# A change to a kernel

A Trainium2 kernel in raw Bass for eight cores. Each change is traced through the code before it is run; then its result is given, and at the end why.

## The inputs

From the reference program:

~~~python
kernel_name = 'mk_macaron_d1_jaxref_1024_d0da2c'
~~~

The reference program's inputs, by name, type and shape, before any split over the cores:

~~~text
L0_attn_hidden_states: float32 [8, 4096, 1024]
L0_attn_w_q: float32 [1024, 1024]
L0_attn_w_k: float32 [1024, 1024]
L0_attn_w_v: float32 [1024, 1024]
L0_attn_w_o: float32 [1024, 1024]
L0_attn_gate: float32 [1]
L0_attn_memory: float32 [1024, 1024]
L0_attn_memory_norm: float32 [1024]
L0_ffn_cn_w1: float32 [1024, 1024]
L0_ffn_cn_b1: float32 [1024]
L0_ffn_cn_w2: float32 [1024, 512]
L0_ffn_cn_b2: float32 [512]
L0_ffn_cn_w3: float32 [512, 256]
L0_ffn_cn_b3: float32 [256]
L0_ffn_cn_w4: float32 [256, 1]
L0_ffn_cn_b4: float32 [1]
L0_ffn_gc_w1: float32 [1024, 512]
L0_ffn_gc_b1: float32 [512]
L0_ffn_gc_w2: float32 [512, 256]
L0_ffn_gc_b2: float32 [256]
L0_ffn_gc_w3: float32 [256, 1]
L0_ffn_gc_b3: float32 [1]
L0_ffn_adaptive_range: float32 [1]
~~~

## The kernel

This version passes the check below. Parts that the changes do not touch are left out, as marked.

~~~python
import numpy as np
from contextlib import ExitStack
import concourse.bass as bass
import concourse.mybir as mybir
from concourse.bass_utils import run_bass_kernel_spmd
F32 = mybir.dt.float32
BF16 = mybir.dt.bfloat16
AF = mybir.ActivationFunctionType
ALU = mybir.AluOpType
AX = mybir.AxisListType
D = 1024
SEQ = 4096
DT = 8
T = 512
NB = SEQ // T
NTT = 4
LN_EPS = 1e-5
# ... lines 18 to 35 stand in the diff
    return "QK", QK_ORDER[n // 16][n % 16 // 8], n // 16, n % 8
# ... lines 37 to 45 left out
    def up(self, key, by=1):
        self.n += by
        self.counts[key] = self.n
        return self.sem, by
    def at(self, key):
        if self.final:
            return self.sem, self.counts[key]
        return self.sem, self.counts.get(key, 1)
# ... lines 54 to 64 left out
    def at(self, key):
        if self.final:
            return self.slots[key]
        return self.slots.get(key, (0, 0))
# ... lines 69 to 72 left out
def emit(plan, final):
# ... lines 74 to 76 left out
    def din(name, shape):
        return nc.dram_tensor(name, shape, F32, kind="ExternalInput").ap()
# ... lines 79 to 92 left out
    xn2_d = nc.dram_tensor("xn2_d", [NB, 128, DT, T], BF16, kind="Internal").ap()
    xn3_d = nc.dram_tensor("xn3_d", [NB, 128, DT, T], BF16, kind="Internal").ap()
    x1_d = nc.dram_tensor("x1_d", [SEQ, D], F32, kind="Internal").ap()
    x2_d = nc.dram_tensor("x2_d", [SEQ, D], F32, kind="Internal").ap()
    top = [1152]
    def sb(name, shape, dt, off=None):
        n = int(np.prod(shape[1:])) * (4 if dt == F32 else 2)
        if off is None:
            off = top[0]
            top[0] += -(-n // 32) * 32
        return nc.alloc_sbuf_tensor_at(name, shape, dt, offset=off), off
    w1, _ = sb("w1", [128, DT, D], BF16)
    w2, _ = sb("w2", [128, DT, 512], BF16)
    w3, _ = sb("w3", [128, 4, 256], BF16)
    w4r, _ = sb("w4r", [128, 2, 128], BF16)
    gw3r, _ = sb("gw3r", [128, 2, 128], BF16)
    wq_sb, xa = sb("wq_sb", [128, DT, D], BF16)
    wk_sb, _ = sb("wk_sb", [128, DT, D], BF16)
    wvo, _ = sb("wvo", [128, DT, D], BF16)
    wmo, xa3 = sb("wmo", [128, DT, D], BF16)
    spill, _ = sb("spill", [128, 2, DT, T], BF16, xa)
    x0_ring, _ = sb("x0_ring", [128, 8, D], F32, xa + 16384)
    wv_st, _ = sb("wv_st", [128, DT, D], BF16, xa)
    wo_st, _ = sb("wo_st", [128, DT, D], BF16, xa + 16384)
    mem_st, _ = sb("mem_st", [128, DT, D], BF16, xa)
    gw1a, _ = sb("gw1a", [128, DT, 512], BF16, xa3)
    gw2a, _ = sb("gw2a", [128, 4, 256], BF16, xa3 + 8192)
    gw1c, _ = sb("gw1c", [128, DT, 512], BF16, xa + 16384)
    gw2c, _ = sb("gw2c", [128, 4, 256], BF16, xa + 16384 + 8192)
    s_f, sf = sb("s_f", [128, DT, D], F32)
    s_bf, sbf = sb("s_bf", [128, DT, D], BF16)
    u_a, _ = sb("u_a", [128, 2, DT, T], BF16, sf)
    v_a, _ = sb("v_a", [128, 2, DT, T], BF16, sf + 16384)
    u_c, _ = sb("u_c", [128, 2, DT, T], BF16, sf)
    v_c, _ = sb("v_c", [128, 2, DT, T], BF16, sf + 16384)
    p1_a, _ = sb("p1_a", [128, DT, T], BF16, sbf)
    h1_a, _ = sb("h1_a", [128, DT, T], BF16, sbf + 8192)
    p1_c, _ = sb("p1_c", [128, DT, T], BF16, sbf)
    h1_c, _ = sb("h1_c", [128, DT, T], BF16, sbf + 8192)
    xt, _ = sb("xt", [128, 2, DT, T], BF16)
    xr, _ = sb("xr", [128, 4, D], F32)
    xtok, _ = sb("xtok", [128, NTT, D], BF16)
    r0 = top[0]
    top[0] += 40960
# ... lines 137 to 152 stand in the diff
    stage3, _ = sb("stage3", [128, DT, T], BF16, r0 + 16384)
    sq, _ = sb("sq", [128, DT, T], BF16, r0 + 24576)
    a_t, _ = sb("a_t", [128, 1280], BF16, r0 + 32768)
    ebuf, _ = sb("ebuf", [128, 2, T], BF16, r0 + 36864)
    den_sb, _ = sb("den_sb", [128, T], F32, r0 + 36864)
    zmn, _ = sb("zmn", [128, DT, 128], BF16, r0 + 38912)
    dtr, _ = sb("dtr", [128, NTT, 32], F32, r0 + 35328)
    A_OFF = [0, 512, 896, 1152]
    idb, _ = sb("idb", [128, 128], BF16)
    mask, _ = sb("mask", [128, T], BF16)
    onesz, _ = sb("onesz", [128, 128], BF16)
    pack, _ = sb("pack", [128, P_N], F32)
    ones32, _ = sb("ones32", [128, 128], F32, r0 + 24576)
    iota_a, _ = sb("iota_a", [128, 128], F32, r0 + 28672)
    iota_b, _ = sb("iota_b", [128, 128], F32, r0 + 29696)
    half, _ = sb("half", [128, 2], F32)
    misc, _ = sb("misc", [128, 16], F32)
# ... lines 170 to 174 left out
    bnq, _ = sb("bnq", [128, 2, NTT, 4, 6], F32)
    mv, _ = sb("mv", [128, 2, NTT, 2], F32)
    st_r, _ = sb("st_r", [128, 32], F32)
    st_nm, _ = sb("st_nm", [128, 32], F32)
    st_nmr, _ = sb("st_nmr", [128, 32], F32)
    st_hr, _ = sb("st_hr", [128, 32], F32)
    st_ir, _ = sb("st_ir", [128, 32], F32, r0 + 24064)
    st_q, _ = sb("st_q", [128, 32], F32, r0 + 24192)
    st_mup, _ = sb("st_mup", [128, 32], F32, r0 + 24320)
    tmp, _ = sb("tmp", [128, 12, 4], F32)
    qsum, _ = sb("qsum", [128, NTT, 4], F32)
    ck, _ = sb("ck", [128, 3, NTT], F32, r0 + 24448)
# ... lines 187 to 196 stand in the diff
    ps = nc.alloc_psum_tensor("ps", [128, 8, 512], F32)
    def sem(name):
        return st.enter_context(nc.semaphore(name))
    def sig(name):
        return Signal(sem(name), plan.setdefault(name, {}), final)
    bank_full = [sem(f"bank_full{i}") for i in range(8)]
    bank_free = [sem(f"bank_free{i}") for i in range(8)]
    banks = Banks(plan.setdefault("banks", {}), final)
    const_ld = sig("const_ld")
    x0_ld = [sig(f"x0_ld{i}") for i in range(8)]
    xr_ld = [sig(f"xr_ld{i}") for i in range(4)]
    xr_st = [sig(f"xr_st{i}") for i in range(4)]
    xt_ld = [sig(f"xt_ld{i}") for i in range(2)]
    spill_st = [sig(f"spill_st{i}") for i in range(2)]
    xn_st = sig("xn_st")
    w1_ld = sig("w1_ld")
# ... lines 213 to 222 left out
    bn_ok = sig("bn_ok")
# ... lines 224 to 229 left out
    turn_ok = sig("turn_ok")
    h1_ok = sig("h1_ok")
# ... lines 232 to 237 stand in the diff
    den_ok = sig("den_ok")
    dtr_ok = sig("dtr_ok")
# ... lines 240 to 245 stand in the diff
        return "ABC".index(ph) * 32 + tile
    def pair(x, p):
        return x[:, 2 * p:2 * p + 2, :]
    def full_at(key):
        bk, use = banks.at(key)
        return bank_full[bk], use + 1
    def freed_at(key):
        bk, use = banks.at(key)
        return bank_free[bk], use + 1
    def tensor_program(te):
# ... lines 256 to 260 left out
        def transposes(ph, b):
            for bk2 in range(4):
                bk = take(("T", ph, b, bk2))
                dst = ps[:, bk, :].bitcast(BF16)
                for half_ in range(2):
                    dt = 2 * bk2 + half_
                    for tt in range(NTT):
                        if bk2 == 0 and half_ == 0:
                            te.wait_ge(*xn_ok.at((ph, b, tt)))
                        i = te.transpose(out=dst[:, half_ * T + tt * 128:half_ * T + tt * 128 + 128],
                                         in_=xtok[:, tt, dt * 128:(dt + 1) * 128],
                                         identity=idb[:, :])
                i.then_inc(bank_full[bk], 1)
        def xt_ready(ph, b):
            if ph == "A" and b < 2:
                te.wait_ge(*freed_at(("T", "P", b, 1)))
                te.wait_ge(*freed_at(("T", "P", b, 3)))
# ... lines 278 to 301 stand in the diff
            if ph == "A" and b == 0 and k == 0:
# ... lines 303 to 352 left out
        def fold_group(which, g):
            src = wv_st if which == "v" else mem_st
            if g == 0:
                te.wait_ge(*(wv_ld if which == "v" else mem_ld).at("ld"))
            dt, eh = g // 2, g % 2
            bk = take(("F", which, g))
            for ct in range(DT):
                i = te.matmul(out=ps[:, bk, :], lhsT=src[:, ct, dt * 128:(dt + 1) * 128],
                              rhs=wo_st[:, ct, eh * T:(eh + 1) * T],
                              start=(ct == 0), stop=(ct == DT - 1))
            i.then_inc(bank_full[bk], 1)
        def value_group(b, g):
            tt, eh = g // 2, g % 2
            if g == 0:
                te.wait_ge(*xt_ld[b % 2].at(("B", b)))
                if b == 0:
                    te.wait_ge(*freed_at(("F", "v", 14)))
                    te.wait_ge(*freed_at(("F", "v", 15)))
            bk = take(("VO", b, g))
            for dt in range(DT):
                i = te.matmul(out=ps[:, bk, :], lhsT=xt[:, b % 2, dt, tt * 128:(tt + 1) * 128],
                              rhs=wvo[:, dt, eh * T:(eh + 1) * T],
                              start=(dt == 0), stop=(dt == DT - 1))
            i.then_inc(bank_full[bk], 1)
# ... lines 377 to 404 left out
        def denominators(b):
            bk = take(("D", b))
            te.wait_ge(*zmn_ok.at(b))
            for dt in range(DT):
                te.matmul(out=ps[:, bk, :], lhsT=zmn[:, dt, :], rhs=sq[:, dt, :],
                          start=(dt == 0), stop=False)
            for jt in range(NTT):
                te.wait_ge(*freed_at(("A", b, jt)))
                n = T - jt * 128
                i = te.matmul(out=ps[:, bk, jt * 128:T], lhsT=onesz[:, :],
                              rhs=a_t[:, A_OFF[jt]:A_OFF[jt] + n], start=False, stop=(jt == NTT - 1))
            i.then_inc(bank_full[bk], 1)
# ... lines 417 to 454 left out
        def filler(ph, b, k, place):
# ... lines 456 to 467 stand in the diff
            layer3(ph, b, k)
# ... lines 469 to 475 left out
        bk = take(("ACTIVE",))
        te.wait_ge(*misc_ok.at("mn"))
        te.matmul(out=ps[:, bk, 0:1], lhsT=ones32[:, :], rhs=mnp,
                  start=True, stop=True).then_inc(bank_full[bk], 1)
# ... lines 480 to 493 left out
        for b in range(NB):
# ... lines 495 to 502 stand in the diff
                for g in range(8):
                    value_group(b, g)
            for which in QK_ORDER[b]:
# ... lines 506 to 512 stand in the diff
            memory_out(b, 0, 0)
            memory_out(b, 0, 1)
            denominators(b)
            for tt in range(NTT):
                for eh in range(2):
# ... lines 518 to 527 stand in the diff
            for k in range(3):
                cycle("C", b, k)
    def scalar_program(s):
        def normalize(ph, b, tt):
            before = {"P": ("P", b - 1), "A": ("A", b - 1) if b else ("P", NB - 1),
                      "B": ("B", b - 1) if b else ("A", NB - 1)}[ph]
            i = 4 * b + tt
            if before[1] >= 0 and tt == 0:
                s.wait_ge(*full_at(("T", before[0], before[1], 3)))
            if ph == "P":
                s.wait_ge(*x0_ld[i % 8].at(i))
                s.wait_ge(*stat_ok.at((ph, b)))
                src, scale, bias = x0_ring[:, i % 8, :], st_r[:, i:i + 1], st_nmr[:, i:i + 1]
            elif ph == "A":
                s.wait_ge(*x_ok.at((ph, i)))
                src, scale, bias = (xr[:, tt, :], tk[:, b % 2, 5, tt:tt + 1],
                                    tk[:, b % 2, 6, tt:tt + 1])
            else:
                s.wait_ge(*stat_ok.at((ph, b)))
                src, scale, bias = xr[:, tt, :], st_r[:, i:i + 1], st_nmr[:, i:i + 1]
            s.activation(out=xtok[:, tt, :], in_=src, func=AF.Identity, scale=scale,
                         bias=bias).then_inc(*xn_ok.up((ph, b, tt)))
        def transposed(ph, b):
            if ph == "P" and b >= 4:
                s.wait_ge(*spill_st[b % 2].at(b - 2))
            if ph in "AB" and b > 0:
                s.wait_ge(*xn_st.at((ph, b - 1)))
            for bk2 in range(2):
                bk, use = banks.at(("T", ph, b, bk2))
# ... lines 557 to 563 stand in the diff
                for half_ in range(2):
                    dt = 2 * bk2 + half_
# ... lines 566 to 568 left out
                        dst = stage3[:, dt, :]
# ... lines 570 to 587 stand in the diff
                src = pair(ffn[ph]["p1"], p)
            if p == 0 and ph == "C" and b == 0 and k == 0:
                s.wait_ge(*full_at(("PL", NB - 1, 3, 1)))
# ... lines 591 to 628 left out
        def fold_group(which, g):
            if g % 2 == 1:
                return
            bk, use = banks.at(("F", which, g))
            s.wait_ge(bank_full[bk], use + 1)
            dst = wvo if which == "v" else wmo
            s.activation(out=dst[:, g // 2, 0:T], in_=ps[:, bk, :],
                         func=AF.Copy).then_inc(bank_free[bk], 1)
        def value_group(b, g):
            bk, use = banks.at(("VO", b, g))
            s.wait_ge(bank_full[bk], use + 1)
            s.activation(out=v_sb[:, g // 2, (g % 2) * T:(g % 2 + 1) * T], in_=ps[:, bk, :],
                         func=AF.Copy).then_inc(bank_free[bk], 1)
# ... lines 642 to 661 stand in the diff
            if k == 2 and b + 1 < NB:
# ... lines 663 to 669 left out
                gnet("C", 2)
# ... lines 671 to 676 stand in the diff
            if n >= 2:
# ... lines 678 to 683 left out
        def denominators(b):
            bk, use = banks.at(("D", b))
            s.wait_ge(bank_full[bk], use + 1)
            s.wait_ge(*freed_at(qk_key(16 * b + 15)))
            s.activation(out=den_sb[:, :], in_=ps[:, bk, :],
                         func=AF.Copy).then_inc(bank_free[bk], 1)
# ... lines 690 to 696 left out
        s.activation(out=tg, in_=pack[:, P_GATE:P_GATE + 1], func=AF.Tanh,
                     scale=0.5).then_inc(*gate_ok.up("gate"))
        for b in range(NB):
            for tt in range(NTT):
# ... lines 701 to 707 stand in the diff
            if b == 5:
# ... lines 709 to 711 left out
            if b == 7:
# ... lines 713 to 728 stand in the diff
                transposed("B", b - 1)
                for g in range(8):
                    value_group(b, g)
# ... lines 732 to 778 stand in the diff
            if ph in "AB" and b > 0:
                v.wait_ge(*xn_st.at((ph, b - 1)))
            for bk2 in range(2, 4):
                bk, use = banks.at(("T", ph, b, bk2))
# ... lines 783 to 789 stand in the diff
                for half_ in range(2):
                    dt = 2 * bk2 + half_
# ... lines 792 to 795 left out
                    i = v.tensor_scalar(out=dst, in0=src[:, half_ * T:(half_ + 1) * T],
# ... lines 797 to 818 stand in the diff
            v.wait_ge(*freed_at(("T", "P" if ph == "A" else "B", NB - 1, 3)))
            step(v.tensor_reduce(out=msum[:, :], in_=macc[:, :, :], axis=AX.X, op=ALU.add))
# ... lines 821 to 837 left out
        def coupled(ph, b, k):
# ... lines 839 to 842 left out
            step(v.tensor_scalar(out=ffn[ph]["cbf"][:, :], in0=ffn[ph]["th"][:, k - 1, :],
# ... lines 844 to 850 stand in the diff
                    i.then_inc(*mul_ok.up((ph, b, k, p)))
# ... lines 852 to 856 left out
        def turn(ph, b):
            u, vv = ffn[ph]["u"][:, b % 2], ffn[ph]["v"][:, b % 2]
            c = ffn[ph]["cbf"][:, :].unsqueeze(1).broadcast_to([128, 2, T])
            for p in range(5):
# ... lines 861 to 863 left out
                if p > 0:
                    v.wait_ge(*turn_ok.at((ph, b, p - 1)))
                    i = v.tensor_tensor(out=pair(vv, p - 1), in0=pair(vv, p - 1),
# ... lines 867 to 886 stand in the diff
            bk, use = banks.at(("F", which, g))
            v.wait_ge(bank_full[bk], use + 1)
            dst = wvo if which == "v" else wmo
            v.tensor_copy(out=dst[:, g // 2, T:D], in_=ps[:, bk, :]).then_inc(bank_free[bk], 1)
# ... lines 891 to 912 stand in the diff
            v.wait_ge(*e_ok.at(n))
            step(v.tensor_scalar(out=ebuf[:, n % 2, :], in0=ebuf[:, n % 2, :], scalar1=1.0,
                                 scalar2=None, op0=ALU.min))
            if which == "q":
                v.scalar_tensor_tensor(out=sq[:, et, :], in0=ps[:, bk, :], scalar=1.0,
# ... lines 918 to 940 stand in the diff
                    v.tensor_copy(out=skt[:, tt, :],
                                  in_=ps[:, bk, :].bitcast(BF16)).then_inc(bank_free[bk], 1)
            for jt in range(NTT):
                bk, use = banks.at(("A", b, jt))
                n = T - jt * 128
# ... lines 946 to 952 stand in the diff
                                    "p (a t) -> p a t", t=128)[:, :, 32 * q:32 * q + 32])
            i.then_inc(*dtr_ok.up(b))
# ... lines 955 to 958 left out
            v.tensor_scalar(out=rlm[:, 0, 0, :], in0=rlm[:, 1, 0, :], scalar1=omg,
                            scalar2=None, op0=ALU.mult)
            step(v.tensor_scalar(out=rlm[:, 0, 1, :], in0=rlm[:, 1, 1, :], scalar1=gact,
                                 scalar2=None, op0=ALU.mult))
            if b < NB - 1:
                if b == 0:
                    step(v.tensor_copy(out=zf[:, :], in_=zacc[:, :]))
                else:
# ... lines 967 to 970 left out
            for tt in range(NTT):
                v.wait_ge(*xr_ld[tt].at(xr_item("B", 4 * b + tt)))
                for eh in range(2):
# ... lines 974 to 976 left out
                    v.scalar_tensor_tensor(out=x, in0=ps[:, bk, :], scalar=rlm[:, 0, 1, tt:tt + 1],
                                           in1=x, op0=ALU.mult, op1=ALU.add).then_inc(bank_free[bk], 1)
                    v.wait_ge(bank_free[bk], use + 1)
                    bk, use = banks.at(("PL", b, tt, eh))
# ... lines 981 to 987 stand in the diff
                    bk, use = banks.at(("S", b, g))
# ... lines 989 to 999 left out
        v.memset(mask[:, 128:T], 1.0)
# ... lines 1001 to 1010 stand in the diff
                      in_=pack[:, P_GW3:P_GW3 + 2].unsqueeze(2).broadcast_to([128, 2, 128]))
# ... lines 1012 to 1020 left out
        bk, use = banks.at(("ACTIVE",))
        v.wait_ge(bank_full[bk], use + 1)
        v.tensor_scalar(out=actv, in0=ps[:, bk, 0:1], scalar1=EPS, scalar2=None,
                        op0=ALU.is_ge).then_inc(bank_free[bk], 1)
        v.wait_ge(bank_free[bk], use + 1)
# ... lines 1026 to 1060 stand in the diff
            for k in range(3):
# ... lines 1062 to 1065 left out
        for tt in range(NTT):
            combine("C", NB - 1, tt)
    def gpsimd_program(g):
        def step(i):
            i.then_inc(*pool_seq.up(pool_seq.n))
            g.wait_ge(*pool_seq.now())
# ... lines 1072 to 1078 left out
        def statistics(ph, b):
# ... lines 1080 to 1086 stand in the diff
            g.tensor_tensor(out=st_nmr[:, c], in0=st_nm[:, c], in1=st_r[:, c],
                            op=ALU.mult).then_inc(*stat_ok.up((ph, b)))
# ... lines 1089 to 1154 left out
        def store_xn(ph, b):
            g.wait_ge(*freed_at(("T", ph, b, 1)))
            g.wait_ge(*freed_at(("T", ph, b, 3)))
# ... lines 1158 to 1164 stand in the diff
            for t in range(n):
                g.dma_start(out=dst[:, t, 0:width],
                            in_=src[t * 128:(t + 1) * 128, :]).then_inc(*signal.up(key, 16))
# ... lines 1168 to 1205 left out
            store_tiles("A", b - 1)
# ... lines 1207 to 1214 left out
            store_tiles("B", b)
# ... lines 1216 to 1219 left out
            store_tiles("C", b)
        for tt in range(NTT):
            g.wait_ge(*xr_st[tt].at(xr_item("C", 4 * (NB - 1) + tt)))
    def sync_program(q):
        def load_tiles(ph, b):
            src = {"A": hs, "B": x1_d, "C": x2_d}[ph]
            for tt in range(NTT):
# ... lines 1227 to 1233 left out
                q.dma_start(out=xr[:, tt, :],
                            in_=src[i * 128:(i + 1) * 128, :]).then_inc(*xr_ld[tt].up(n, 16))
        def load_xt(ph, b):
# ... lines 1237 to 1249 stand in the diff
                q.wait_ge(*xn_st.at(("A" if ph == "B" else "B", b)))
            q.dma_start(out=xt[:, b % 2], in_=src[b]).then_inc(*xt_ld[b % 2].up((ph, b), 16))
# ... lines 1252 to 1257 left out
        load_tiles("A", 0)
# ... lines 1259 to 1265 left out
            load_tiles("A", b)
        for b in range(NB):
            load_tiles("B", b)
# ... lines 1269 to 1272 left out
        load_tiles("C", 0)
# ... lines 1274 to 1277 left out
            load_tiles("C", b)
# ... lines 1279 to 1324 left out
~~~

## The check

Each version is built for the chip and then run in the instruction-level simulator with its race detector on. The run must end, and the outputs must be finite and agree with the reference within bounds. A version can fail by a data race, a semaphore race, a deadlock, NaN or inf, wrong values, a read of memory that it has not written, or a refusal by the build. The simulator fills memory that was never written with NaN and refuses most reads of bytes that still belong to an earlier tile.

## Change 1, to the kernel above

~~~diff
--- before.py
+++ after.py
@@ -18,18 +18,16 @@
 EPS = 1e-6
 P_B1, P_B2, P_B3, P_GB1, P_GB2, P_MN, P_W4, P_GW3 = 0, 8, 12, 14, 18, 20, 28, 30
 P_GATE, P_B4, P_GB3, P_AR, P_N = 32, 33, 34, 35, 36
-TWIST = [(4, True), (5, True), (6, False), (7, False),
-         (0, False), (1, False), (2, True), (3, True)]
-FILL = [(2, 1, 3), (2, 1, 3), (2, 2, 0)]
-P_UV0 = [range(0, 0), range(0, 5), range(5, 10), range(10, 16),
+K_TILES = (0, 1, 6, 7)
+U_TILES = (2, 3, 4, 5)
+V_TILES = (0, 1, 6, 7)
+NG = 24
+FILL = [(2, 2, 5), (2, 2, 5), (3, 3, 0)]
+P_UV0 = [range(0, 0), range(0, 8), range(8, 16), range(16, 24),
          range(0, 0), range(0, 0), range(0, 0), range(0, 0)]
 P_UV1 = [range(0, 0), range(0, 0), range(0, 0), range(0, 0),
-         range(0, 4), range(4, 7), range(7, 11), range(11, 16)]
+         range(0, 6), range(6, 11), range(11, 17), range(17, 24)]
 QK_ORDER = ["qk"] + ["kq"] * (NB - 1)
-def uv_part(ph, b, g):
-    if ph == "C" and b == 0:
-        return g % 8, g >= 8
-    return g // 2, g % 2 == 1
 def qk_index(which, b, et):
     return 16 * b + 8 * QK_ORDER[b].index(which) + et
 def qk_key(n):
@@ -137,16 +135,21 @@
     ffn = {}
     for ph in "AC":
         ffn[ph] = dict(
-            w1n=sb("w1n_" + ph, [128, 4, D], BF16, r0)[0],
+            w1n=sb("w1n_" + ph, [128, 4, D], BF16, r0 if ph == "A" else xa)[0],
             h2=sb("h2_" + ph, [128, 4, T], BF16, r0 + 16384)[0],
             h3=sb("h3_" + ph, [128, 2, T], BF16, r0 + 20480)[0],
             ctr=sb("ctr_" + ph, [128, 12, 32], F32, r0 + 22528)[0],
-            tq=sb("tq_" + ph, [128, D], F32, r0 + 32768)[0],
+            kt=sb("kt_" + ph, [128, 2, T], F32, r0 + 32768)[0],
+            xs=sb("xs_" + ph, [128, 4, T], BF16, r0 + 36864)[0],
             cbf=sb("cbf_" + ph, [128, T], BF16, r0 + 30720)[0],
             th=sb("th_" + ph, [128, 3, T], F32, r0 + 24576)[0])
+    tq_a, _ = sb("tq_a", [128, 2, D], F32, r0 + 8192)
+    tq_7, _ = sb("tq_7", [128, NTT, D], F32, sf)
+    tq_c, _ = sb("tq_c", [128, NTT, D], F32, xa + 32768)
     ffn["A"].update(u=u_a, v=v_a, p1=p1_a, h1=h1_a)
     ffn["C"].update(u=u_c, v=v_c, p1=p1_c, h1=h1_c)
     stage2, _ = sb("stage2", [128, DT, T], BF16, r0 + 8192)
+    stage2x, _ = sb("stage2x", [128, 2, DT, T], BF16, sf + 16384)
     v_sb, _ = sb("v_sb", [128, NTT, D], BF16, r0)
     skt, _ = sb("skt", [128, NTT, D], BF16, r0 + 8192)
     sk, _ = sb("sk", [128, DT, T], BF16, r0 + 16384)
@@ -187,10 +190,10 @@
     tk, _ = sb("tk", [128, 2, 8, NTT], F32)
     rlm, _ = sb("rlm", [128, 2, 2, NTT], F32, r0 + 35840)
     macc, _ = sb("macc", [128, DT, NB], F32)
-    msum, _ = sb("msum", [128, DT], F32, r0 + 35968)
-    m_bf, _ = sb("m_bf", [128, DT], BF16, r0 + 36000)
-    h1g, _ = sb("h1g", [128, 4], BF16, r0 + 36032)
-    h2g, _ = sb("h2g", [128, 2], BF16, r0 + 36064)
+    msum, _ = sb("msum", [128, DT], F32, r0 + 31744)
+    m_bf, _ = sb("m_bf", [128, DT], BF16, r0 + 31776)
+    h1g, _ = sb("h1g", [128, 4], BF16, r0 + 31808)
+    h2g, _ = sb("h2g", [128, 2], BF16, r0 + 31840)
     zacc, _ = sb("zacc", [128, DT], F32, r0 + 35904)
     zf, _ = sb("zf", [128, DT], F32, r0 + 35936)
     assert top[0] <= 229344, top[0]
@@ -232,6 +235,9 @@
     ctr_ok = sig("ctr_ok")
     tok_ok = sig("tok_ok")
     x_ok = sig("x_ok")
+    xs_ok = sig("xs_ok")
+    tq_ok = sig("tq_ok")
+    zinit_ok = sig("zinit_ok")
     msum_ok = sig("msum_ok")
     c0_ok = sig("c0_ok")
     e_ok = sig("e_ok")
@@ -240,6 +246,12 @@
     rlm_ok = sig("rlm_ok")
     zmn_ok = sig("zmn_ok")
     sbf_ok = sig("sbf_ok")
+    def spread_buffer(ph, b, tt):
+        if ph == "C":
+            return tq_c[:, tt, :]
+        return tq_7[:, tt, :] if b == NB - 1 else tq_a[:, tt % 2, :]
+    def stage_a(b):
+        return stage2x[:, b - (NB - 2)] if b >= NB - 2 else stage2
     def xt_item(ph, b):
         return "ABC".index(ph) * NB + b
     def xr_item(ph, tile):
@@ -278,24 +290,22 @@
             else:
                 te.wait_ge(*xt_ld[b % 2].at((ph, b)))
         def uv_group(ph, b, g):
-            et, is_v = uv_part(ph, b, g)
+            et, part = g // 3, g % 3
+            cols = slice(et * 128, (et + 1) * 128)
             slot = b % 2
             if g == 0:
                 xt_ready(ph, b)
-                if ph == "A" and b == 0:
-                    te.wait_ge(*w1_ld.at("w1"))
-            if is_v and et == 0:
+                te.wait_ge(*xs_ok.at((ph, b)))
                 te.wait_ge(*w1n_ok.at(ph))
             bk = take(("UV", ph, b, g))
-            for dt in range(DT):
-                if not is_v:
-                    lhs = w1[:, dt, et * 128:(et + 1) * 128]
+            for n in range(4):
+                if part == 0:
+                    lhs, rhs = w1[:, K_TILES[n], cols], ffn[ph]["xs"][:, n, :]
+                elif part == 1:
+                    lhs, rhs = w1[:, U_TILES[n], cols], xt[:, slot, U_TILES[n], :]
                 else:
-                    wt, neg = TWIST[dt]
-                    lhs = (ffn[ph]["w1n"][:, wt - 2, et * 128:(et + 1) * 128] if neg
-                           else w1[:, wt, et * 128:(et + 1) * 128])
-                i = te.matmul(out=ps[:, bk, :], lhsT=lhs, rhs=xt[:, slot, dt, :],
-                              start=(dt == 0), stop=(dt == DT - 1))
+                    lhs, rhs = ffn[ph]["w1n"][:, n, cols], xt[:, slot, V_TILES[n], :]
+                i = te.matmul(out=ps[:, bk, :], lhsT=lhs, rhs=rhs, start=(n == 0), stop=(n == 3))
             i.then_inc(bank_full[bk], 1)
         def layer2(ph, b, k):
             bks = [take(("L2", ph, b, k, et)) for et in range(4)]
@@ -456,12 +466,14 @@
             for g in fill_range(k, place):
                 if b + 1 < NB and not (ph == "A" and b == 0):
                     uv_group(ph, b + 1, g)
-                if ph == "A" and b in (2, 4):
-                    fold_group("v" if b == 2 else "m", g)
-                if ph == "A" and b == NB - 1 and g % 2 == 0:
-                    value_group(0, g // 2)
+                if ph == "A" and b in (2, 4) and g % 3 < 2:
+                    fold_group("v" if b == 2 else "m", g // 3 * 2 + g % 3)
+                if ph == "A" and b == NB - 1 and g % 3 == 0:
+                    value_group(0, g // 3)
         def cycle(ph, b, k):
             layer2(ph, b, k)
+            if ph == "A" and b > 1 and k == 0:
+                transposes("A", b - 2)
             filler(ph, b, k, 0)
             if ph == "C" and b == 0 and k == 0:
                 gnet("C", 1)
@@ -495,8 +507,6 @@
             for k in range(3):
                 if b > 0 or k > 0:
                     cycle("A", b, k)
-            if b > 0:
-                transposes("A", b - 1)
         for b in range(NB):
             if b > 0:
                 transposes("B", b - 1)
@@ -506,7 +516,7 @@
                 for et in range(DT):
                     qk_group(b, which, et)
             if b == 0:
-                transposes("A", NB - 1)
+                transposes("A", NB - 2)
             if b < NB - 1:
                 sk_transposes(b)
             scores(b)
@@ -518,10 +528,12 @@
                     if tt > 0:
                         memory_out(b, tt, eh)
                     local_out(b, tt, eh)
+                if b == 0 and tt == 1:
+                    transposes("A", NB - 1)
             if b < NB - 1:
                 for g in range(16):
                     state_group(b, g)
-        for g in range(16):
+        for g in range(NG):
             uv_group("C", 0, g)
         transposes("B", NB - 1)
         for b in range(NB):
@@ -557,7 +569,7 @@
                 src = ps[:, bk, :].bitcast(BF16)
                 s.wait_ge(bank_full[bk], use + 1)
                 if ph == "A":
-                    s.activation(out=pair(stage2, bk2),
+                    s.activation(out=pair(stage_a(b), bk2),
                                  in_=src.rearrange("p (a t) -> p a t", a=2),
                                  func=AF.Copy).then_inc(bank_free[bk], 1)
                     continue
@@ -570,18 +582,37 @@
                     i = s.activation(out=dst, in_=src[:, half_ * T:(half_ + 1) * T],
                                      func=AF.Copy, accum_out=macc[:, dt, b:b + 1])
                 i.then_inc(bank_free[bk], 1)
-        def u_group(ph, b, g):
-            et, is_v = uv_part(ph, b, g)
-            if is_v:
+        def k_group(ph, b, g):
+            et = g // 3
+            if g % 3 != 0:
                 return
             bk, use = banks.at(("UV", ph, b, g))
+            if et >= 2:
+                s.wait_ge(*freed_at(("UV", ph, b, g - 4)))
+            elif b > 0:
+                s.wait_ge(*freed_at(("UV", ph, b - 1, NG + g - 4)))
             s.wait_ge(bank_full[bk], use + 1)
-            s.activation(out=ffn[ph]["u"][:, b % 2, et, :], in_=ps[:, bk, :], func=AF.Identity,
-                         bias=pack[:, P_B1 + et:P_B1 + et + 1]).then_inc(bank_free[bk], 1)
+            s.activation(out=ffn[ph]["kt"][:, et % 2, :], in_=ps[:, bk, :],
+                         func=AF.Copy).then_inc(bank_free[bk], 1)
+        def spread(ph, b, tt):
+            x, t, sc = xr[:, tt, :], spread_buffer(ph, b, tt), tk[:, b % 2]
+            s.wait_ge(*tok_ok.at((ph, b)))
+            s.wait_ge(*xr_ld[tt].at(xr_item(ph, 4 * b + tt)))
+            if ph == "A" and b < NB - 1:
+                if tt < 2 and b > 0:
+                    s.wait_ge(*xn_st.at((ph, b - 1)))
+                elif tt >= 2:
+                    s.wait_ge(*x_ok.at((ph, 4 * b + tt - 2)))
+            elif ph == "C" and b > 0:
+                s.wait_ge(*x_ok.at((ph, 4 * b + tt - 4)))
+            for q, src, m, a in ((0, 2, 1, 3), (1, 3, 2, 4), (2, 0, 2, 4), (3, 1, 1, 3)):
+                i = s.activation(out=t[:, q * 256:(q + 1) * 256],
+                                 in_=x[:, src * 256:(src + 1) * 256], func=AF.Identity,
+                                 scale=sc[:, m, tt:tt + 1], bias=sc[:, a, tt:tt + 1])
+            i.then_inc(*tq_ok.up((ph, b, tt)))
         def gelu1(ph, b, k, p):
             if k == 0:
-                g = 2 * (2 * p + 1) if uv_part(ph, b, 1)[1] else 2 * p + 1
-                s.wait_ge(*freed_at(("UV", ph, b, g)))
+                s.wait_ge(*freed_at(("UV", ph, b, 3 * (2 * p + 1) + 1)))
                 src = ffn[ph]["u"][:, b % 2, 2 * p:2 * p + 2, :]
             else:
                 s.wait_ge(*pre_ok.at((ph, b, k, p)))
@@ -642,20 +673,29 @@
         def filler(ph, b, k, place):
             for g in fill_range(k, place):
                 if b + 1 < NB and not (ph == "A" and b == 0):
-                    u_group(ph, b + 1, g)
-                if ph == "A" and b in (2, 4):
-                    fold_group("v" if b == 2 else "m", g)
-                if ph == "A" and b == NB - 1 and g % 2 == 0:
-                    value_group(0, g // 2)
+                    k_group(ph, b + 1, g)
+                if ph == "A" and b in (2, 4) and g % 3 < 2:
+                    fold_group("v" if b == 2 else "m", g // 3 * 2 + g % 3)
+                if ph == "A" and b == NB - 1 and g % 3 == 0:
+                    value_group(0, g // 3)
         def cycle(ph, b, k):
             if k > 0:
                 for p in range(4):
                     gelu1(ph, b, k, p)
                 filler(ph, b, k - 1, 2)
-            if ph == "A" and b > 0 and k > 0:
-                normalize("A", b - 1, 2 * k - 2)
-                normalize("A", b - 1, 2 * k - 1)
+            if b > 0 and k == 1:
+                spread(ph, b - 1, 1)
+                if ph == "A":
+                    normalize("A", b - 1, 0)
+            if b > 0 and k == 2:
+                spread(ph, b - 1, 3)
+                if ph == "A":
+                    normalize("A", b - 1, 1)
+            if ph == "A" and b > 1 and k == 0:
+                normalize("A", b - 2, 3)
             gelu2(ph, b, k)
+            if ph == "A" and b > 1 and k == 0:
+                transposed("A", b - 2)
             filler(ph, b, k, 0)
             if ph == "C" and b == 0 and k == 0:
                 gnet("C", 1)
@@ -671,6 +711,10 @@
             tanh4(ph, b, k)
             if ph == "C" and b == 0 and k == 0:
                 gnet("C", 3)
+            if b > 0 and k < 2:
+                spread(ph, b - 1, 2 * k)
+            if ph == "A" and b > 0 and k == 2:
+                normalize("A", b - 1, 2)
         def elu(b, which, et):
             n = qk_index(which, b, et)
             bk, use = banks.at(("QK", which, b, et))
@@ -701,7 +745,7 @@
                 normalize("P", b, tt)
             transposed("P", b)
             for g in P_UV0[b]:
-                u_group("A", 0, g)
+                k_group("A", 0, g)
             if b == 4:
                 for p in range(4):
                     gelu1("A", 0, 0, p)
@@ -713,16 +757,14 @@
                 s.wait_ge(*misc_ok.at("misc"))
                 tanh4("A", 0, 0)
             for g in P_UV1[b]:
-                u_group("A", 1, g)
+                k_group("A", 1, g)
         for layer in (1, 2, 3):
             gnet("A", layer)
         for b in range(NB):
-            if b > 1:
-                transposed("A", b - 2)
             for k in range(3):
                 if b > 0 or k > 0:
                     cycle("A", b, k)
-        transposed("A", NB - 2)
+        normalize("A", NB - 2, 3)
         nc.scalar.preload_act_table_set("exp_and_others")
         for b in range(NB):
             if b > 0:
@@ -732,47 +774,51 @@
             for which in QK_ORDER[b]:
                 for et in range(DT):
                     elu(b, which, et)
-                if b == 0 and which == "q":
+                if b == 0 and which == "k":
+                    transposed("A", NB - 2)
+                    for tt in range(NTT):
+                        spread("A", NB - 1, tt)
                     for tt in range(NTT):
                         normalize("A", NB - 1, tt)
+            denominators(b)
             if b == 0:
                 transposed("A", NB - 1)
-            denominators(b)
             for tt in range(NTT):
                 normalize("B", b, tt)
             if b < NB - 1:
                 for g in range(16):
                     state_group(b, g)
         nc.scalar.preload_act_table_set("gelu_and_others")
-        for g in range(16):
-            u_group("C", 0, g)
+        for g in range(NG):
+            k_group("C", 0, g)
         transposed("B", NB - 1)
         for p in range(4):
             gelu1("C", 0, 0, p)
         for b in range(NB):
             for k in range(3):
                 cycle("C", b, k)
+        for tt in range(NTT):
+            spread("C", NB - 1, tt)
     def vector_program(v):
         def step(i):
             i.then_inc(*dve_seq.up(dve_seq.n))
             v.wait_ge(*dve_seq.now())
-        def statistics(ph, b):
-            if b >= 2:
+        def statistics(ph, b, tt):
+            if tt == 0 and b >= 2:
                 v.wait_ge(*stat2_ok.at((ph, b - 2)))
-            elif ph == "B":
+            elif tt == 0 and ph == "B":
                 v.wait_ge(*stat2_ok.at(("P", NB - 2 + b)))
-            for tt in range(NTT):
-                if ph == "P":
-                    v.wait_ge(*x0_ld[(4 * b + tt) % 8].at(4 * b + tt))
-                    src = x0_ring[:, (4 * b + tt) % 8, :]
-                else:
-                    v.wait_ge(*freed_at(("PL", b, tt, 1)))
-                    src = xr[:, tt, :]
-                for q in range(4):
-                    i = v.bn_stats(out=bnq[:, b % 2, tt, q, :], in_=src[:, q * 256:(q + 1) * 256])
-                step(i)
-                i = v.bn_aggr(out=mv[:, b % 2, tt, :], in_=bnq[:, b % 2, tt, :, :])
-            i.then_inc(*bn_ok.up((ph, b)))
+            if ph == "P":
+                v.wait_ge(*x0_ld[(4 * b + tt) % 8].at(4 * b + tt))
+                src = x0_ring[:, (4 * b + tt) % 8, :]
+            else:
+                v.wait_ge(*freed_at(("PL", b, tt, 1)))
+                src = xr[:, tt, :]
+            for q in range(4):
+                i = v.bn_stats(out=bnq[:, b % 2, tt, q, :], in_=src[:, q * 256:(q + 1) * 256])
+            step(i)
+            v.bn_aggr(out=mv[:, b % 2, tt, :],
+                      in_=bnq[:, b % 2, tt, :, :]).then_inc(*bn_ok.up((ph, b, tt)))
         def transposed(ph, b):
             if ph == "P" and b >= 4:
                 v.wait_ge(*spill_st[b % 2].at(b - 2))
@@ -783,7 +829,7 @@
                 src = ps[:, bk, :].bitcast(BF16)
                 v.wait_ge(bank_full[bk], use + 1)
                 if ph == "A":
-                    v.tensor_copy(out=pair(stage2, bk2),
+                    v.tensor_copy(out=pair(stage_a(b), bk2),
                                   in_=src.rearrange("p (a t) -> p a t",
                                                     a=2)).then_inc(bank_free[bk], 1)
                     continue
@@ -797,22 +843,54 @@
                                         scalar1=1.0, scalar2=0.0, op0=ALU.mult, op1=ALU.add,
                                         accum_out=macc[:, dt, b:b + 1])
                 i.then_inc(bank_free[bk], 1)
-        def v_group(ph, b, g):
-            et, is_v = uv_part(ph, b, g)
-            if not is_v:
+        def uv_group(ph, b, g):
+            et, part = g // 3, g % 3
+            if part == 0:
                 return
+            k_done = freed_at(("UV", ph, b, 3 * et))
             bk, use = banks.at(("UV", ph, b, g))
+            v.wait_ge(*k_done)
             v.wait_ge(bank_full[bk], use + 1)
-            v.tensor_copy(out=ffn[ph]["v"][:, b % 2, et, :],
-                          in_=ps[:, bk, :]).then_inc(bank_free[bk], 1)
-        def negate_w1(ph):
+            if part == 1:
+                v.scalar_tensor_tensor(out=ffn[ph]["u"][:, b % 2, et, :], in0=ps[:, bk, :],
+                                       scalar=pack[:, P_B1 + et:P_B1 + et + 1],
+                                       in1=ffn[ph]["kt"][:, et % 2, :], op0=ALU.add,
+                                       op1=ALU.add).then_inc(bank_free[bk], 1)
+            else:
+                v.tensor_tensor(out=ffn[ph]["v"][:, b % 2, et, :], in0=ps[:, bk, :],
+                                in1=ffn[ph]["kt"][:, et % 2, :],
+                                op=ALU.add).then_inc(bank_free[bk], 1)
+        def feature_sums(ph, b):
+            if ph == "A" and b < 2:
+                v.wait_ge(*freed_at(("T", "P", b, 1)))
+                v.wait_ge(*freed_at(("T", "P", b, 3)))
+            else:
+                v.wait_ge(*xt_ld[b % 2].at((ph, b)))
+            if b > 0:
+                v.wait_ge(*full_at(("UV", ph, b - 1, NG - 3)))
+            elif ph == "C":
+                v.wait_ge(*full_at(("D", NB - 1)))
+            x, xs = xt[:, b % 2], ffn[ph]["xs"]
+            v.tensor_tensor(out=xs[:, 0:2, :], in0=x[:, 0:2, :], in1=x[:, 4:6, :], op=ALU.add)
+            v.tensor_tensor(out=xs[:, 2:4, :], in0=x[:, 6:8, :], in1=x[:, 2:4, :],
+                            op=ALU.add).then_inc(*xs_ok.up((ph, b)))
+        def prepare_w1(ph):
+            w1n = ffn[ph]["w1n"]
             if ph == "A":
                 v.wait_ge(*w1_ld.at("w1"))
             else:
-                v.wait_ge(*full_at(("PL", NB - 1, 3, 1)))
-            for t in range(4):
-                i = v.tensor_scalar(out=ffn[ph]["w1n"][:, t, :], in0=w1[:, 2 + t, :],
-                                    scalar1=-1.0, scalar2=None, op0=ALU.mult)
+                v.wait_ge(*freed_at(("QK", "q", NB - 1, DT - 1)))
+            f = -1.0 if ph == "A" else -2.0
+            v.scalar_tensor_tensor(out=w1n[:, 0:2, :], in0=w1[:, 0:2, :], scalar=f,
+                                   in1=w1[:, 4:6, :], op0=ALU.mult, op1=ALU.subtract)
+            i = v.scalar_tensor_tensor(out=w1n[:, 2:4, :], in0=w1[:, 6:8, :], scalar=f,
+                                       in1=w1[:, 2:4, :], op0=ALU.mult, op1=ALU.subtract)
+            if ph == "A":
+                step(i)
+                v.tensor_tensor(out=w1[:, 4:6, :], in0=w1[:, 4:6, :], in1=w1[:, 0:2, :],
+                                op=ALU.subtract)
+                i = v.tensor_tensor(out=w1[:, 2:4, :], in0=w1[:, 2:4, :], in1=w1[:, 6:8, :],
+                                    op=ALU.subtract)
             i.then_inc(*w1n_ok.up(ph))
         def mean_of_tokens(ph):
             v.wait_ge(*freed_at(("T", "P" if ph == "A" else "B", NB - 1, 1)))
@@ -844,7 +922,7 @@
                                  scalar1=kap, scalar2=c0[ph], op0=ALU.mult, op1=ALU.add))
             term = p1 if k == 1 else u
             if k == 1:
-                v.wait_ge(*freed_at(("UV", ph, b, 15)))
+                v.wait_ge(*freed_at(("UV", ph, b, NG - 1)))
             for p in range(5):
                 if p < 4:
                     i = v.tensor_tensor(out=pair(term, p), in0=pair(vv, p), in1=c, op=ALU.mult)
@@ -867,20 +945,11 @@
                                         in1=pair(u, p - 1), op=ALU.subtract)
             step(i)
         def combine(ph, b, tt):
-            i = xr_item(ph, 4 * b + tt)
-            x, t, sc = xr[:, tt, :], ffn[ph]["tq"], tk[:, b % 2]
-            v.wait_ge(*tok_ok.at((ph, b)))
-            v.wait_ge(*xr_ld[tt].at(i))
-            if b > 0 or tt > 0:
-                v.wait_ge(*x_ok.at((ph, 4 * b + tt - 1)))
-            for q, src, m, a in ((0, 2, 1, 3), (1, 3, 2, 4), (2, 0, 2, 4), (3, 1, 1, 3)):
-                ins = v.tensor_scalar(out=t[:, q * 256:(q + 1) * 256],
-                                      in0=x[:, src * 256:(src + 1) * 256],
-                                      scalar1=sc[:, m, tt:tt + 1], scalar2=sc[:, a, tt:tt + 1],
-                                      op0=ALU.mult, op1=ALU.add)
-            step(ins)
-            v.scalar_tensor_tensor(out=x, in0=x, scalar=sc[:, 0, tt:tt + 1], in1=t[:, :],
-                                   op0=ALU.mult, op1=ALU.add).then_inc(*x_ok.up((ph, 4 * b + tt)))
+            x = xr[:, tt, :]
+            v.wait_ge(*tq_ok.at((ph, b, tt)))
+            v.scalar_tensor_tensor(out=x, in0=x, scalar=tk[:, b % 2, 0, tt:tt + 1],
+                                   in1=spread_buffer(ph, b, tt), op0=ALU.mult,
+                                   op1=ALU.add).then_inc(*x_ok.up((ph, 4 * b + tt)))
         def fold_group(which, g):
             if g % 2 == 0:
                 return
@@ -891,22 +960,27 @@
         def filler(ph, b, k, place):
             for g in fill_range(k, place):
                 if b + 1 < NB and not (ph == "A" and b == 0):
-                    v_group(ph, b + 1, g)
-                if ph == "A" and b in (2, 4):
-                    fold_group("v" if b == 2 else "m", g)
+                    uv_group(ph, b + 1, g)
+                if ph == "A" and b in (2, 4) and g % 3 < 2:
+                    fold_group("v" if b == 2 else "m", g // 3 * 2 + g % 3)
         def cycle(ph, b, k):
             if k == 0 and b > 0:
                 token_couplings(ph, b - 1)
             if k > 0:
                 coupled(ph, b, k)
+                if b > 0:
+                    combine(ph, b - 1, 2 * k - 2)
                 filler(ph, b, k - 1, 2)
                 if k == 1:
                     turn(ph, b)
                 if b > 0:
-                    combine(ph, b - 1, 2 * k - 2)
                     combine(ph, b - 1, 2 * k - 1)
+            if ph == "A" and b > 1 and k == 0:
+                transposed("A", b - 2)
             filler(ph, b, k, 0)
             filler(ph, b, k, 1)
+            if k == 2 and b + 2 < NB:
+                feature_sums(ph, b + 2)
         def elu(b, which, et):
             n = qk_index(which, b, et)
             bk, use = banks.at(("QK", which, b, et))
@@ -918,23 +992,25 @@
                                        in1=ebuf[:, n % 2, :], op0=ALU.add,
                                        op1=ALU.max).then_inc(bank_free[bk], 1)
             else:
-                if et == 0 and b > 0:
-                    v.wait_ge(*xn_st.at(("B", b - 1)))
+                if et == 0:
+                    v.wait_ge(*(xn_st.at(("B", b - 1)) if b else tok_ok.at(("A", NB - 1))))
                 v.scalar_tensor_tensor(out=sk[:, et, :], in0=ps[:, bk, :], scalar=1.0,
                                        in1=ebuf[:, n % 2, :], op0=ALU.add, op1=ALU.max,
                                        accum_out=zacc[:, et:et + 1]).then_inc(bank_free[bk], 1)
         def attention(b):
+            if b == 0:
+                step(v.memset(zmn[:, :, :], 0.0))
+                v.tensor_copy(out=zmn[:, :, 1:128:32],
+                              in_=pack[:, P_MN:P_MN + DT].unsqueeze(2).broadcast_to([128, DT, 4])
+                              ).then_inc(*zmn_ok.up(0))
             for which in QK_ORDER[b]:
                 for et in range(DT):
                     elu(b, which, et)
-                if b == 0 and which == "q":
-                    for tt in range(NTT):
-                        combine("A", NB - 1, tt)
             if b == 0:
-                transposed("A", NB - 1)
+                transposed("A", NB - 2)
             if b < NB - 1:
                 if b == 0:
-                    v.wait_ge(*xn_st.at(("A", NB - 1)))
+                    v.wait_ge(*xn_st.at(("A", NB - 3)))
                 for tt in range(NTT):
                     bk, use = banks.at(("ST", b, tt))
                     v.wait_ge(bank_full[bk], use + 1)
@@ -946,7 +1022,14 @@
                 v.wait_ge(bank_full[bk], use + 1)
                 v.tensor_tensor(out=a_t[:, A_OFF[jt]:A_OFF[jt] + n], in0=ps[:, bk, 0:n],
                                 in1=mask[:, 0:n], op=ALU.mult).then_inc(bank_free[bk], 1)
+            if b == 0:
+                for tt in range(NTT):
+                    combine("A", NB - 1, tt)
+            if b == NB - 1:
+                prepare_w1("C")
             v.wait_ge(*freed_at(("D", b)))
+            if b == NB - 1:
+                feature_sums("C", 0)
             for q in range(4):
                 i = v.transpose(out=dtr[32 * q:32 * q + 32, :, :],
                                 in_=den_sb[32 * q:32 * q + 32, :].rearrange(
@@ -981,7 +1064,11 @@
                     v.wait_ge(bank_full[bk], use + 1)
                     v.scalar_tensor_tensor(out=x, in0=ps[:, bk, :], scalar=rlm[:, 0, 0, tt:tt + 1],
                                            in1=x, op0=ALU.mult, op1=ALU.add).then_inc(bank_free[bk], 1)
-            statistics("B", b)
+                statistics("B", b, tt)
+                if b == 0 and tt == 1:
+                    transposed("A", NB - 1)
+            if b == 0:
+                v.wait_ge(*xn_st.at(("A", NB - 1)))
             if b < NB - 1:
                 for g in range(16):
                     dt, eh = g // 2, g % 2
@@ -1001,10 +1088,6 @@
         v.memset(ones32[:, :], 1.0)
         step(v.memset(onesz[:, :], 0.0))
         v.memset(onesz[:, 0:128:32], 1.0)
-        step(v.memset(zmn[:, :, :], 0.0))
-        v.tensor_copy(out=zmn[:, :, 1:128:32],
-                      in_=pack[:, P_MN:P_MN + DT].unsqueeze(2).broadcast_to([128, DT, 4])
-                      ).then_inc(*zmn_ok.up(0))
         v.tensor_copy(out=w4r[:, :, :],
                       in_=pack[:, P_W4:P_W4 + 2].unsqueeze(2).broadcast_to([128, 2, 128]))
         v.tensor_copy(out=gw3r[:, :, :],
@@ -1026,35 +1109,36 @@
         v.tensor_tensor(out=gact, in0=gsig, in1=actv, op=ALU.mult).then_inc(*misc_ok.up("misc"))
         v.wait_ge(*misc_ok.at("misc"))
         for b in range(NB):
-            statistics("P", b)
+            for tt in range(NTT):
+                statistics("P", b, tt)
             if b > 0:
                 transposed("P", b - 1)
+                if b == 1:
+                    prepare_w1("A")
+                    feature_sums("A", 0)
                 for g in P_UV0[b - 1]:
-                    v_group("A", 0, g)
+                    uv_group("A", 0, g)
+                if b == 4:
+                    feature_sums("A", 1)
                 for g in P_UV1[b - 1]:
-                    v_group("A", 1, g)
-            if b == 1:
-                negate_w1("A")
+                    uv_group("A", 1, g)
         transposed("P", NB - 1)
         mean_of_tokens("A")
         for g in P_UV1[NB - 1]:
-            v_group("A", 1, g)
+            uv_group("A", 1, g)
         coupling_offset("A")
         for b in range(NB):
-            if b > 1:
-                transposed("A", b - 2)
             for k in range(3):
                 if b > 0 or k > 0:
                     cycle("A", b, k)
-        transposed("A", NB - 2)
         token_couplings("A", NB - 1)
         for b in range(NB):
             if b > 0:
                 transposed("B", b - 1)
             attention(b)
-        negate_w1("C")
-        for g in range(16):
-            v_group("C", 0, g)
+        for g in range(NG):
+            uv_group("C", 0, g)
+        feature_sums("C", 1)
         transposed("B", NB - 1)
         mean_of_tokens("C")
         for b in range(NB):
@@ -1080,7 +1164,7 @@
             c = slice(4 * b, 4 * b + 4)
             mean, var = mv[:, b % 2, :, 0], mv[:, b % 2, :, 1]
             t0, t1, t2 = tmp[:, 0, :], tmp[:, 1, :], tmp[:, 2, :]
-            g.wait_ge(*bn_ok.at((ph, b)))
+            g.wait_ge(*bn_ok.at((ph, b, NTT - 1)))
             ts_(t0, var, LN_EPS, None, ALU.add)
             tt_(st_r[:, c], t0, half[:, 0:1].broadcast_to([128, 4]), ALU.pow)
             ts_(st_nm[:, c], mean, -1.0, None, ALU.mult)
@@ -1158,7 +1242,7 @@
             if ph == "P":
                 g.dma_start(out=xn1_d[b], in_=spill[:, b % 2]).then_inc(*spill_st[b % 2].up(b, 16))
             elif ph == "A":
-                g.dma_start(out=xn2_d[b], in_=stage2[:, :, :]).then_inc(*xn_st.up((ph, b), 16))
+                g.dma_start(out=xn2_d[b], in_=stage_a(b)[:, :, :]).then_inc(*xn_st.up((ph, b), 16))
             else:
                 g.dma_start(out=xn3_d[b], in_=stage3[:, :, :]).then_inc(*xn_st.up((ph, b), 16))
         def load(dst, src, n, signal, key, width):
@@ -1237,13 +1321,11 @@
             src = {"A": xn1_d, "B": xn2_d, "C": xn3_d}[ph]
             n = xt_item(ph, b) - 2
             if n < NB:
-                q.wait_ge(*freed_at(("UV", "A", n, 14)))
-                q.wait_ge(*freed_at(("UV", "A", n, 15)))
+                q.wait_ge(*freed_at(("UV", "A", n, NG - 1)))
             elif n < 2 * NB:
                 q.wait_ge(*freed_at(("QK", QK_ORDER[n - NB][1], n - NB, DT - 1)))
             else:
-                q.wait_ge(*freed_at(("UV", "C", n - 2 * NB, 7)))
-                q.wait_ge(*freed_at(("UV", "C", n - 2 * NB, 15)))
+                q.wait_ge(*freed_at(("UV", "C", n - 2 * NB, NG - 1)))
             if ph == "A":
                 q.wait_ge(*spill_st[b % 2].at(b))
             else:
~~~

### Trace

1. Hunks in order.
- Constants: NG=24 groups per UV block; FILL and the P_UV ranges.
- Buffers: w1n_C moves to xa; `tq` becomes kt (r0+32768) and xs (r0+36864); tq_a, tq_7, tq_c and stage2x are added.
- msum, m_bf, h1g, h2g move to r0+31744 and up.
- Signals xs_ok, tq_ok, zinit_ok; helpers spread_buffer and stage_a.
- PE: uv_group has three parts of four matmuls; the order of transposes("A") changes.
- Scalar: u_group becomes k_group; spread is added; the order of normalize and transposed changes.
- Vector: statistics per tile, uv_group, feature_sums, prepare_w1, shorter combine, zmn initialised in attention(0), feature_sums("C", 0) inside attention(7).
- GpSimd: the bn_ok key and the stage_a store. Sync: load_xt waits on NG - 1.

2. Counts. FILL gives 2+2+5, 2+2+5, 3+3+0 = 9+9+6 = 24. P_UV0 gives 8+8+8, P_UV1 gives 6+5+6+7, both 24. Fold groups: g%3<2 maps g=0,1,3,4,...,22 to 0..15. Value groups: g%3==0 maps to 0..7. These agree with the consumers.

3. Algebra of the UV split. In phase A, w1n[0:2] = -w1[0:2] - w1[4:6], then w1[4:6] becomes w4-w0. In phase C, w1 is already modified, so -2*w0 - (w4-w0) = -w0-w4, the same value. `step(i)` separates the reads of w1 from its update, and a step waits for the last of the two reads. Closed.

4. Operands. uv_group takes one PSUM input (ps) and one SBUF input (kt); the Trainium skill's PSUM page allows at most one tensor input from PSUM to a VectorE instruction. kt and xs start at partition 0. Legal. No new buffer uses top[0], so space does not grow.

5. kt has two slots, et%2. Scalar group et=2 (g=6) waits for freed g=2, which is the V part of et=0. At a block change, g=0 waits for the previous block's g=20 (et=6, V) and g=3 for 23. Vector parts wait `k_done`, the scalar write. First, middle and last trips are ordered.

6. kt_C overlays a_t, dtr and rlm: slot 1 covers r0+34816..36864. Could k_group("C",0,3) overwrite rlm while attention(7) reads it? Scalar first runs normalize("B",7,0), which waits stat_ok(B,7). That follows bn_ok(B,7,3), which follows freed PL(7,3,1), the last rlm use. Closed.

7. tq_a is r0+8192..16384, exactly stage2. spread(A,b-1,0) waits xn_st(A,b-2), so the store has read stage2. The next write of stage2 by transposed("A",b-1) needs T full, hence xn_ok of tile 3, hence x_ok of the last combine. Tiles 2 and 3 reuse the slots after x_ok of tt-2. Closed.

8. tq_7 and stage2x lie on u_a and v_a. spread(A,7) waits tok_ok(A,7), after couplings. stage2x[0] covers v_a slot 0, whose user is block 6; T(A,6) full follows combine(A,6,3), later than turn(A,6) on the vector queue. Before the state groups vector waits xn_st(A,7). The order in which GpSimd produces tok_ok(A,7) and stores xn A,6 is in lines left out.

9. Order at attention(0). Scalar: elu q, elu k, transposed(A,6), spreads, normalize A,7, denominators. Vector: elus, transposed(A,6), skt, a_t, combine A,7, then wait on D. PE: QK, transposes(A,6), sk, scores, memory_out, denominators, transposes(A,7) after tt=1. Normalize needs combine, combine needs scores, scores need none of the later scalar work. No cycle appears in the printed lines.

10. zmn at r0+38912 is now initialised in attention(0), because xs covers it. Vector has drained the U and V banks of UV A,7 before, so PE has read xs_A. PE's denominators(0) wait zmn_ok(0). Closed.

11. feature_sums("C",0) overwrites r0+36864..40960: xs is 4*512*2 = 4096 bytes. Residents of that range in attention are ebuf and `den_sb ... r0 + 36864` (512*4 = 2048 bytes, 36864..38912) and zmn (38912..40960). The zmn half is guarded by `v.wait_ge(*full_at(("D", NB - 1)))`: PE has finished reading zmn. ebuf has been consumed by the elus. Is den_sb still needed?

12. The vector order in attention(7) is: `v.wait_ge(*freed_at(("D", b)))`, `feature_sums("C", 0)`, then `v.transpose(out=dtr[...], in_=den_sb[32 * q:32 * q + 32, :]...)`. Freed D is the increment of scalar's copy `out=den_sb`. So scalar fills den_sb, the wait confirms it, and the next vector write, `xs[:, 0:2, :]`, is 2*512*2 = 2048 bytes at r0+36864: every byte of den_sb. The four transposes then read that range. The values read are pairs of bf16 feature sums taken as fp32, in place of the denominators, so dtr, rlm and the outputs of block 7 are wrong.

13. Is there also a missing order? After the xs write there is only `.then_inc(*xs_ok.up((ph, b)))` on the second add; no step, no vector wait on xs_ok stands before the transposes. The Trainium skill's VectorE page says the DRAIN does not make a same-engine read-after-write safe and that a semaphore is needed; it measured one intervening op as removing the stale read, but that is a timing effect, not a semaphore order. The kernel itself puts `step` or a self-wait between such pairs, as before bn_aggr and in the local_out chain. So the transposes read bytes written by an unordered earlier vector instruction: a race on the same memory, present on every schedule.

14. Remaining: tq_c lies on wvo, which the value groups finished with long before. w1n_C at xa waits freed QK q of block 7, the last wq use. Closed.

15. Ranking. The certain fault is den_sb overwritten by xs in attention(7). It is first met as an unordered write and read on the vector engine, which the race detector sees when the transpose runs; the wrong values would follow only at the end comparison. A possible hang from unseen GpSimd order ranks below it. The forecast is a data race, with wrong values as the second reading.

Verdict before the run: it fails with a data race (chance of passing: 4 in 100).

### Result

The version read memory that it had not written, or went out of bounds.

~~~text
RuntimeError: Attempt to read data for sbuf tensor den_sb_102 (id: 65) accessed memory that's potentially conflicting with
  - xs_C_87 (line 101, 
~~~

## Trying a fix

Step 12 found this fault. The refused read of den_sb_102 is its vector transpose in attention(7), and the conflicting tile, xs_C_87, is what feature_sums("C", 0) wrote; the message is cut after it. The sums must follow the transposes' completion, not only scalar's copy.

~~~diff
--- before.py
+++ after.py
@@ -1029,6 +1029,4 @@
                 prepare_w1("C")
             v.wait_ge(*freed_at(("D", b)))
-            if b == NB - 1:
-                feature_sums("C", 0)
             for q in range(4):
                 i = v.transpose(out=dtr[32 * q:32 * q + 32, :, :],
@@ -1044,4 +1042,6 @@
             step(v.tensor_scalar(out=rlm[:, 0, 1, :], in0=rlm[:, 1, 1, :], scalar1=gact,
                                  scalar2=None, op0=ALU.mult))
+            if b == NB - 1:
+                feature_sums("C", 0)
             if b < NB - 1:
                 if b == 0:
~~~

The sums now follow the four transposes and the stepped rlm product, so den_sb has been consumed; xs ends at r0+40960 and starts above dtr and rlm. No count or space total changes. PE needs xs_ok only after block 7's outputs, so no cycle arises. The wait on the xt load was already met earlier in the failing run. The main risk is a fault in phase C that the first one hid. Chance of passing: 77 in 100.

The patched version passed the check.

The run confirms that the sums of `feature_sums("C", 0)` can follow the stepped `rlm` product, with the rest of the change kept; the patched version was not run on a chip. The patch cures the fault and adds no wait. It gives up only starting these sums before the transposes. Another place would be ahead of the vector's `uv_group("C", 0, g)` loop; no run tested that. The fault in phase C that the forecast feared did not show.

## Why change 1 failed

The rule is the check's own: the simulator refuses most reads of bytes that another tensor now holds. The earlier kernel had no vector write to those bytes between the wait for `freed_at(("D", b))` and the transposes.

A chip would be harmed too (not run): the VectorE queue is strict FIFO by the Trainium skill's PSUM page, so block 7 would be scaled by values made from feature sums.

The trace in hindsight. Steps 11 and 12 reached the cause, with the right bytes. Step 13 was right about the missing order as well: "So the transposes read bytes written by an unordered earlier vector instruction: a race on the same memory". Step 15 went wrong in the class: it assumed that the race detector would be the first to object.

The stated check "refuses most reads of bytes that still belong to an earlier tile", and that rule applies at the read whether or not a semaphore orders the pair; even a `step` after the adds would leave the read wrong. Program order alone, as step 12 wrote it down, already gave the answer.

The possible hang that step 15 ranked below never rested on a printed line, and the patched version, with the same GpSimd order, passed.

To carry over. When a call that fills an overlaid buffer is placed between the wait for a producer and the read of its result, compare the byte ranges; if the new name overwrites bytes of the old one that are still to be read, the checker refuses most such reads under the old name, even where the write and the read are ordered.
